# A change to a kernel

A Trainium2 kernel in raw Bass. Each change is traced through the code before it is run; then its result is given, and at the end why.

## The inputs

From the reference program:

~~~python
kernel_name = 'mk_adj_seq_d1_adj_r2_d04b78'
~~~

The reference program's inputs, by name, type and shape:

~~~text
x: float32 [2048, 256]
adj: int32 [2048, 2048]
L0_gnn_Wq: float32 [256, 256]
L0_gnn_bq: float32 [256]
L0_gnn_Wk: float32 [256, 256]
L0_gnn_bk: float32 [256]
L0_gnn_Wv: float32 [256, 256]
L0_gnn_bv: float32 [256]
L0_gnn_Wo: float32 [256, 256]
L0_gnn_bo: float32 [256]
L0_gnn_W1: float32 [1024, 256]
L0_gnn_b1: float32 [1024]
L0_gnn_W2: float32 [256, 1024]
L0_gnn_b2: float32 [256]
L0_gnn_ln1_g: float32 [256]
L0_gnn_ln1_b: float32 [256]
L0_gnn_ln2_g: float32 [256]
L0_gnn_ln2_b: float32 [256]
~~~

## The kernel

This version passes the check below. Parts that the changes do not touch are left out, as marked.

~~~python
from contextlib import ExitStack
import concourse.bass as bass
from concourse import mybir
F32 = mybir.dt.float32
F16 = mybir.dt.float16
BF16 = mybir.dt.bfloat16
I32 = mybir.dt.int32
ALU = mybir.AluOpType
ACT = mybir.ActivationFunctionType
AX = mybir.AxisListType
P = 128
N = 2048
D = 256
H = 8
DK = D // H
FF = 1024
T = N // P
KD = D // P
FB = FF // P
SLOTS = 8
LIST = 16
QUARTER = N // 4
SELF = SLOTS
VIRT = SLOTS + 1
ALLS = SLOTS + 2
SCALE = 1.0 / float(DK) ** 0.5
EPS = 1e-5
MASKED = -1e30
VCOLS = D + 2 * H + 1
BIAS = 5 * D
ADJ_RING = 4
CODE_RING = 4
LAG = 5
OUT_LAG = 6
def build(nc, x, x_t, adj, w_kvq, bias_row, w_o, w_1, b_1, w_2, ln_rows, ln1_columns, out):
    kv_table = nc.dram_tensor("kv_table", (N, 2 * D), F32).ap()
    with ExitStack() as ctx:
        def sb(name, shape, dt=F32):
            return ctx.enter_context(nc.sbuf_tensor(name, shape, dt))
        def sem(name):
            return ctx.enter_context(nc.semaphore(name))
# ... lines 42 to 49 left out
        ones = sb("ones", [P, P])
# ... lines 51 to 53 left out
        before = sb("before", [P, P])
# ... lines 55 to 57 left out
        kv = sb("kv", [P, T, 2 * D])
# ... lines 59 to 61 left out
        count = sb("count", [P, T])
        xt = sb("xt", [P, ADJ_RING, KD, P])
        adj_ring = sb("adj_ring", [P, ADJ_RING, N], I32)
# ... lines 65 to 67 left out
        gath = sb("gath", [P, 2, SLOTS, 2 * D])
        idx_ring = sb("idx_ring", [P, 2, SLOTS], I32)
# ... lines 70 to 84 left out
        small = sb("small", [P, 8, T])
# ... lines 86 to 98 left out
        coded = pv[:].rearrange("p u s d -> p (u s d)")[:, 0:CODE_RING * N // 2].bitcast(F16).rearrange("p (r n) -> p r n", n=N)
        onehot16 = adj_ring[:, 0, 0:N // 2].bitcast(F16).rearrange("p (t n) -> p t n", t=T)
        onehot = adj_ring[:, 1].bitcast(F32).rearrange("p (t n) -> p t n", t=T)
# ... lines 102 to 117 left out
        psum = ctx.enter_context(nc.psum_tensor("psum", [P, 8, 512], F32))
        bank = [psum[:, b] for b in range(8)]
# ... lines 120 to 125 left out
        gathered = [sem(f"gathered{i}") for i in range(2)]
# ... lines 127 to 131 left out
        kv_product = sem("kv_product")
        q_product = sem("q_product")
        kv_stored = sem("kv_stored")
        q_stored = sem("q_stored")
        table_written = sem("table_written")
        diag_cleared = sem("diag_cleared")
        mask_cast = sem("mask_cast")
        coded_ready = sem("coded_ready")
        cands_ready = sem("cands_ready")
# ... lines 141 to 151 left out
        onehot16_ready = sem("onehot16_ready")
        onehot_ready = sem("onehot_ready")
        listed_count = sem("listed_count")
        misses_ready = sem("misses_ready")
        misses_summed = sem("misses_summed")
        flag_ready = sem("flag_ready")
        idx_staged = sem("idx_staged")
        vlist_product = sem("vlist_product")
        vq_product = sem("vq_product")
        vidx_ready = sem("vidx_ready")
        v_step = sem("v_step")
# ... lines 163 to 212 left out
        def wait(eng, s, value):
            if not isinstance(value, int) or value > 0:
                eng.wait_ge(s, value)
        def wait_alone(eng, s, value):
            eng.wait_ge(s, value)
            eng.sem_inc(passed, 1)
        def steps(eng, step):
            for t in range(0, OUT_LAG):
                step(t, t % 2)
            with eng.Fori(OUT_LAG // 2, T // 2) as g:
                t = g * 2
                step(t, 0)
                step(t + 1, 1)
            for t in range(T, T + OUT_LAG):
                step(t, t % 2)
        def on(t, lag):
            return not isinstance(t, int) or 0 <= t - lag < T
        def both_ways(eng, fast, dense):
            eng.wait_ge(flag_ready, 1)
            flag = eng.value_load(flag_i[0:1, 0:1], min_val=0, max_val=1)
            with eng.If(flag < 1):
                fast()
            with eng.Else():
                dense()
        @block.sync
        def _(sp):
            sp.dma_start(wkvq[:], w_kvq.rearrange("(k p) n -> p k n", p=P)).then_inc(weights_in, 16)
            sp.wait_ge(bias_zeroed, 1)
            for r in range(3):
                sp.dma_start(b_raw[32 * r:32 * r + 1, :], bias_row).then_inc(biases_in, 16)
            for r in range(ADJ_RING):
                sp.dma_start(adj_ring[:, r], adj[bass.ts(r, P), :]).then_inc(adj_in[r], 16)
                sp.dma_start(xt[:, r], x_t[r].rearrange("p (k n) -> p k n", k=KD)).then_inc(xt_in[r], 16)
            with sp.Fori(1, T // ADJ_RING) as g:
                i = g * ADJ_RING
                for r in range(ADJ_RING):
                    sp.wait_ge(mask_cast, i + (r + 1 - ADJ_RING))
                    sp.dma_start(adj_ring[:, r], adj[bass.ds((i + r) * P, P), :]).then_inc(adj_in[r], 16)
                    sp.wait_ge(q_product, i + (r + 1 - ADJ_RING))
                    sp.dma_start(xt[:, r], x_t[bass.ds(i + r, 1)].rearrange("t p (k n) -> p (t k) n", k=KD)).then_inc(xt_in[r], 16)
            sp.dma_start(wo[:], w_o.rearrange("(k p) n -> p k n", p=P)).then_inc(late_weights_in, 16)
            sp.dma_start(w1[:], w_1.rearrange("(k p) n -> p k n", p=P)).then_inc(late_weights_in, 16)
            sp.dma_start(w2[:], w_2.rearrange("(k p) n -> p k n", p=P)).then_inc(late_weights_in, 16)
            sp.dma_start(b1[:], b_1).then_inc(late_weights_in, 16)
            sp.dma_start(ln1_cols[:], ln1_columns).then_inc(late_weights_in, 16)
            for r in range(4):
                sp.dma_start(ln[:, r], ln_rows[r:r + 1, :].to_broadcast([P, D])).then_inc(late_weights_in, 16)
            def step(t, u, dense):
                if on(t, 0):
                    wait(sp, r1_ready, t - 1)
                    sp.dma_start(xr[:, u], x[bass.ds(t * P, P), :]).then_inc(xr_in[u], 16)
                    if dense:
                        if isinstance(t, int) and t == 0:
                            sp.wait_ge(vlist_product, 1)
                        wait(sp, d_mask_step, 2 * t)
                        sp.dma_start(adj_ring[:, 0], adj[bass.ds(t * P, P), :]).then_inc(dense_adj_in, 16)
                if on(t, OUT_LAG):
                    sp.wait_ge(out_ready, t - (OUT_LAG - 1))
                    sp.dma_start(out[bass.ds((t - OUT_LAG) * P, P), :], outs[:, u]).then_inc(stored[u], 16)
            both_ways(sp, lambda: steps(sp, lambda t, u: step(t, u, False)),
                      lambda: steps(sp, lambda t, u: step(t, u, True)))
            for u in range(2):
                sp.wait_ge(stored[u], 16 * T // 2)
        @block.gpsimd
        def _(pool):
            nc.gpsimd.memset(b_raw, 0.0).then_inc(bias_zeroed, 1)
            nc.gpsimd.memset(not_eye_i[:], 1).then_inc(pool_consts, 1)
            nc.gpsimd.memset(ones[:], 1.0).then_inc(pool_consts, 1)
            nc.gpsimd.memset(ones_bf[:], 1.0).then_inc(pool_consts, 1)
            nc.gpsimd.memset(eye[:], 0.0).then_inc(pool_consts, 1)
            nc.gpsimd.memset(minus_half[:], -0.5).then_inc(pool_consts, 1)
            nc.gpsimd.memset(table_end[:], float(N)).then_inc(pool_consts, 1)
            nc.gpsimd.iota(lists[:, :, LIST], [[-P, T]], base=N, channel_multiplier=-1,
                           allow_small_or_imprecise_dtypes=True).then_inc(pool_consts, 1)
            pool.wait_ge(pool_consts, 7)
            nc.gpsimd.affine_select(out=not_eye_i[:], in_=not_eye_i[:], compare_op=ALU.not_equal, fill=0.0,
                                    base=0, pattern=[[-1, P]], channel_multiplier=1).then_inc(pool_consts, 1)
            nc.gpsimd.iota(col_no[:], [[-1, N]], base=N, channel_multiplier=0,
                           allow_small_or_imprecise_dtypes=True).then_inc(pool_consts, 1)
            nc.gpsimd.affine_select(out=not_eye[:], in_=ones[:], compare_op=ALU.not_equal, fill=0.0,
                                    base=0, pattern=[[-1, P]], channel_multiplier=1).then_inc(pool_consts, 1)
            nc.gpsimd.affine_select(out=eye[:], in_=eye[:], compare_op=ALU.not_equal, fill=1.0,
                                    base=0, pattern=[[-1, P]], channel_multiplier=1).then_inc(pool_consts, 1)
            nc.gpsimd.affine_select(out=before[:], in_=ones[:], compare_op=ALU.is_gt, fill=0.0,
                                    base=0, pattern=[[1, P]], channel_multiplier=-1).then_inc(pool_consts, 1)
            pool.wait_ge(pool_consts, 12)
            def clear_diagonal(i, r):
                pool.wait_ge(adj_in[r], i * (16 // ADJ_RING) + 16)
                blk = adj_ring[:, r, bass.ds((i + r) * P, P)]
                nc.gpsimd.tensor_tensor(blk, blk, not_eye_i[:], ALU.mult).then_inc(diag_cleared, 1)
            for r in range(ADJ_RING):
                clear_diagonal(0, r)
            pool.wait_ge(bias_step, 6)
            nc.gpsimd.memset(gath[:].rearrange("p u s d -> p (u s d)"), 0.0).then_inc(gath_zeroed, 1)
            with pool.Fori(1, T // ADJ_RING) as g:
                for r in range(ADJ_RING):
                    clear_diagonal(g * ADJ_RING, r)
            for h in range(2):
                pool.wait_ge(mask_cast, T - 1 + h)
                nc.gpsimd.memset(adj_ring[:, 2 + h].bitcast(F32), 0.0).then_inc(gath_v_zeroed, 1)
            pool.wait_ge(table_written, 16 * T)
            pool.wait_ge(gath_zeroed, 1)
            def rows_of(ix, dst, done, slots=range(SLOTS)):
                for s in slots:
                    pool.indirect_dma_start(dst[:, s, :], None, kv_table,
                                            bass.IndirectOffsetOnAxis(ap=ix[:, s:s + 1], axis=0),
                                            bounds_check=N - 1, oob_is_err=False).then_inc(done, 16)
            def gather(t, u):
                wait_alone(pool, idx_staged, t + 1)
                if not isinstance(t, int) or t > 1:
                    wait_alone(pool, pv_ready, t - 1)
                rows_of(idx_ring[:, u], gath[:, u], gathered[u])
            def rstd(t, u, mv, res, mv_sem, var_sem, res_sem):
                wait_alone(pool, mv_sem, t + 1)
                nc.gpsimd.tensor_scalar(res[:, u, 0:1], mv[:, u, 1:2], EPS, None, ALU.add).then_inc(var_sem, 1)
                pool.wait_ge(var_sem, t + 1)
                nc.gpsimd.tensor_tensor(res[:, u, 1:2], res[:, u, 0:1], minus_half[:], ALU.pow).then_inc(res_sem, 1)
            def keep(t, u):
                row = h1keep[:, t % 4] if isinstance(t, int) else h1keep[:, bass.ds(t % 4, 1)].rearrange("p a n -> p (a n)")
                if not isinstance(t, int) or t > 3:
                    wait_alone(pool, r2_ready, t - 3)
                wait_alone(pool, normed, t + 1)
                nc.gpsimd.tensor_tensor(row, xn[:, u], ln[:, 0], ALU.mult).then_inc(h1_scaled, 1)
                wait_alone(pool, h1_scaled, t + 1)
                nc.gpsimd.tensor_tensor(row, row, ln[:, 1], ALU.add).then_inc(h1_kept, 1)
            def step(t, u, dense):
                if not dense and (not isinstance(t, int) or 1 <= t < T - 1):
                    gather(t + 1, 1 - u)
                if on(t, 2):
                    keep(t - 2, u)
                if on(t, 1):
                    rstd(t - 1, 1 - u, mv1, rstd1, mv1_ready, var1_ready, rstd1_ready)
                if on(t, LAG):
                    rstd(t - LAG, 1 - u, mv2, rstd2, mv2_ready, var2_ready, rstd2_ready)
            gather(0, 0)
            wait_alone(pool, idx_staged, 2)
            rows_of(idx_ring[:, 1], gath[:, 1], gathered[1], range(SLOTS // 2))
            pool.wait_ge(gath_v_zeroed, 2)
            pool.wait_ge(vidx_ready, 1)
            rows_of(vidx[:], gath_v, v_gathered)
            rows_of(idx_ring[:, 1], gath[:, 1], gathered[1], range(SLOTS // 2, SLOTS))
            def fast():
                for t in range(0, OUT_LAG):
                    step(t, t % 2, False)
                with pool.Fori(OUT_LAG // 2, (T - 2) // 2) as g:
                    t = g * 2
                    step(t, 0, False)
                    step(t + 1, 1, False)
                for t in range(T - 2, T + OUT_LAG):
                    step(t, t % 2, False)
            both_ways(pool, fast, lambda: steps(pool, lambda t, u: step(t, u, True)))
        @block.tensor
        def _(pe):
            mm, tr = nc.tensor.matmul, nc.tensor.transpose
            def bias(dst, first, at):
                mm(dst, ones_bf[0:96, :], bias_parts[:, at:at + dst.shape[-1]], start=first, stop=False)
            pe.wait_ge(weights_in, 16)
            pe.wait_ge(pool_consts, 12)
            pe.wait_ge(bias_step, 6)
            with pe.Fori(0, T // ADJ_RING) as g:
                i = g * ADJ_RING
                for r in range(ADJ_RING):
                    b = r % 2
                    pe.wait_ge(xt_in[r], i * (16 // ADJ_RING) + 16)
                    pe.wait_ge(kv_stored, i + (r + 1))
                    bias(bank[b], True, 0)
                    for k in range(KD):
                        last = mm(bank[b], xt[:, r, k], wkvq[:, k, 0:2 * D], start=False, stop=k == KD - 1)
                    last.then_inc(kv_product, 1)
                    pe.wait_ge(q_stored, i + (r + 1))
                    bias(bank[2 + b][:, 0:D], True, 2 * D)
                    for k in range(KD):
                        last = mm(bank[2 + b][:, 0:D], xt[:, r, k], wkvq[:, k, 2 * D:3 * D], start=False, stop=k == KD - 1)
                    last.then_inc(q_product, 1)
            pe.wait_ge(overflow_marked, 1)
            mm(bank[7][0:T, 0:P], small[:, 0], ones[:], start=True, stop=True).then_inc(totals_summed, 1)
            mm(bank[6][:, 0:T], before[:], small[:, 0], start=True, stop=False)
            pe.wait_ge(totals_copied, 1)
            mm(bank[6][:, 0:T], vdata[0:T, 0:P], before[0:T, 0:T], start=False, stop=True).then_inc(places_summed, 1)
            pe.wait_ge(onehot16_ready, 1)
            for t in range(T):
                last = mm(bank[5][:, 0:SLOTS + 1], onehot16[:, t], lists[:, t, SLOTS:LIST + 1], start=t == 0, stop=t == T - 1)
            last.then_inc(vlist_product, 1)
            pe.wait_ge(misses_ready, 2)
            mm(bank[4][0:1, 0:2], ones[:, 0:1], small[:, 4, 0:2], start=True, stop=True).then_inc(misses_summed, 1)
            def post(t, u, first=None):
                if on(t, 1):
                    pe.wait_ge(pv_ready, t)
                    if first and on(t, 0):
                        first(t, u)
                    wait(pe, ctx_copied, t - 1)
                    for k in range(KD):
                        for s in range(ALLS):
                            last = mm(bank[1][:, bass.ts(k, P)], pv[:, 1 - u, s, bass.ts(k, P)], eye[:],
                                      start=k == 0 and s == 0, stop=s == ALLS - 1, skip_group_check=True)
                    last.then_inc(ctx_summed, 1)
                if on(t, 1):
                    pe.wait_ge(ctx_copied, t)
                    wait(pe, r1_ready, t - 1)
                    bias(bank[2][:, 0:D], True, 3 * D)
                    for k in range(KD):
                        last = mm(bank[2][:, 0:D], ctx_t[:, k], wo[:, k], start=False, stop=k == KD - 1)
                    last.then_inc(wo_done, 1)
                if u == 1 and on(t, 3):
                    pe.wait_ge(h1_copied, t - 1)
                    for g in range(FB // 2):
                        wait(pe, relu_done, 2 * (t - 3) + g - 1)
                        for j in range(2):
                            for k in range(KD):
                                f = 2 * g + j
                                last = mm(bank[4 + g % 2][:, bass.ts(j, 2 * P)], w1[:, k, bass.ts(f, P)],
                                          h1_t[:, k].rearrange("p a b -> p (a b)"),
                                          start=k == 0 and j == 0, stop=k == KD - 1, skip_group_check=True)
                        last.then_inc(ff1_ready, 1)
                if u == 0 and on(t, 4):
                    pe.wait_ge(relu_done, 2 * (t - 4) + FB // 2)
                    for v in range(2):
                        wait(pe, r2_ready, t - 5 + v)
                        bias(bank[6 + v][:, 0:D], True, 4 * D)
                        for f in range(FB):
                            last = mm(bank[6 + v][:, 0:D], hid[:, f, v], w2[:, f], start=False, stop=f == FB - 1)
                        last.then_inc(ff2_done, 1)
                if on(t, 1):
                    pe.wait_ge(normed, t)
                    wait(pe, h1_copied, t - 1)
                    for k in range(KD):
                        last = tr(bank[3][:, bass.ts(k, P)], xn[:, 1 - u, bass.ts(k, P)], eye[:])
                    last.then_inc(h1_turned, 1)
            def fetch_virtual(t, u):
                pe.wait_ge(turned_ready, t + 1)
                wait(pe, pv_ready, t)
                mm(bank[0][:, 0:VCOLS], turned[:, u], vdata[:], start=True, stop=True).then_inc(merged, 1)
            def fast():
                pe.wait_ge(onehot_ready, 1)
                for t in range(T):
                    last = mm(bank[4][:, 0:D], onehot[:, t], q[:, t], start=t == 0, stop=t == T - 1)
                last.then_inc(vq_product, 1)
                pe.wait_ge(v_done, 1)
                fetch_virtual(0, 0)
                steps(pe, lambda t, u: post(t, u, fetch_virtual))
            def dense():
                def heads(t):
                    if not isinstance(t, int) or t > 1:
                        wait_alone(pe, ctx_copied, t - 1)
                    with pe.Fori(0, H) as h:
                        n = t * H + h
                        k0, m0 = n * 10, n * 14
                        pe.wait_ge(d_staged, k0 + 1)
                        tr(bank[1][0:DK, 0:P], d_q, eye[:]).then_inc(d_product, 1)
                        for c in range(4):
                            pe.wait_ge(d_staged, k0 + 2 + c)
                            for j in range(4):
                                last = tr(bank[1][0:DK, bass.ts(j, P)], d_k[:, 4 * c + j], eye[:])
                            last.then_inc(d_product, 1)
                            pe.wait_ge(d_staged, k0 + 3 + c)
                            mm(bank[0], d_qt, d_t[0:DK], start=True, stop=True).then_inc(d_product, 1)
                        pe.wait_ge(d_exp, n + 1)
                        for c in range(4):
                            if c:
                                pe.wait_ge(d_staged, k0 + 6 + c)
                            for j in range(4):
                                last = tr(bank[1][:, bass.ts(j, P)], d_p[:, bass.ts(4 * c + j, P)], eye[:])
                            last.then_inc(d_product, 1)
                            pe.wait_ge(d_staged, k0 + 7 + c)
                            for j in range(4):
                                m = 4 * c + j
                                last = mm(bank[0][:, 0:DK], d_t[:, bass.ts(j, P)],
                                          kv[:, m, bass.ds(h * DK + D, DK)], start=m == 0, stop=m == T - 1)
                        last.then_inc(d_product, 1)
                def step(t, u):
                    if on(t, 0):
                        heads(t)
                    post(t, u)
                steps(pe, step)
            pe.wait_ge(late_weights_in, 16 * 9)
            both_ways(pe, fast, dense)
        @block.scalar
        def _(act):
            af = nc.scalar.activation
            with act.Fori(0, T // ADJ_RING) as g:
                i = g * ADJ_RING
                for pair in range(0, ADJ_RING, 2):
                    for u in range(2):
                        t, r = i + (pair + u), pair + u
                        act.wait_ge(diag_cleared, t + 1)
                        act.wait_ge(cands_ready, t + 1)
                        af(coded[:, r], adj_ring[:, r], ACT.Sign, accum_out=count[:, bass.ds(t, 1)]).then_inc(mask_cast, 1)
                    for u in range(2):
                        t = i + (pair + u)
                        kv_rows = kv[:, bass.ds(t, 1)].rearrange("p a n -> p (a n)")
                        act.wait_ge(kv_product, t + 1)
                        af(kv_rows, bank[u], ACT.Copy).then_inc(kv_stored, 1)
                        act.wait_ge(q_product, t + 1)
                        af(q[:, bass.ds(t, 1)].rearrange("p a n -> p (a n)"), bank[2 + u][:, 0:D], ACT.Copy).then_inc(q_stored, 1)
                        act.wait_ge(kv_stored, t + 3)
                        act.dma_start(kv_table[bass.ds(t * P, P), :], kv_rows).then_inc(table_written, 16)
            def index(dst, codes, done):
                af(dst, codes, ACT.Identity, bias=table_end[:, 0:1], scale=-1.0).then_inc(done, 1)
            def stage_idx(t, u):
                wait(act, gathered[u], (t - u) * (SLOTS * 8))
                src = lists[:, t, 0:SLOTS] if isinstance(t, int) else lists[:, bass.ds(t, 1), 0:SLOTS].rearrange("p a s -> p (a s)")
                index(idx_ring[:, u], src, idx_staged)
            act.wait_ge(lists_done, 1)
            stage_idx(0, 0)
            stage_idx(1, 1)
            act.wait_ge(vlist_product, 1)
            index(vidx[:], bank[5][:, 0:SLOTS], vidx_ready)
            def ctx_copy(t, u):
                act.wait_ge(ctx_summed, t + 1)
                wait(act, wo_done, t)
                af(ctx_t[:].rearrange("p a b -> p (a b)"), bank[1][:, 0:D], ACT.Copy).then_inc(ctx_copied, 1)
            def relus(t):
                for g in range(FB // 2):
                    act.wait_ge(ff1_ready, 2 * (t - 3) + g + 1)
                    if g == 0:
                        wait(act, ff2_done, t - 3)
                    for j in range(2):
                        f = 2 * g + j
                        last = af(hid[:, f].rearrange("p a b -> p (a b)"), bank[4 + g % 2][:, bass.ts(j, 2 * P)],
                                  ACT.Relu, bias=b1[:, f:f + 1])
                    last.then_inc(relu_done, 1)
            def h1_copy(t, u):
                act.wait_ge(h1_turned, t + 1)
                wait(act, ff1_ready, 2 * (t - u))
                for k in range(KD):
                    last = af(h1_t[:, k, u], bank[3][:, bass.ts(k, P)], ACT.Identity,
                              bias=ln1_cols[:, KD + k:KD + k + 1], scale=ln1_cols[:, k:k + 1])
                last.then_inc(h1_copied, 1)
            def post(t, u):
                if u == 1 and on(t, 3):
                    relus(t)
                if on(t, 1):
                    h1_copy(t - 1, 1 - u)
            def fast():
                act.wait_ge(onehot16_ready, 1)
                af(onehot.rearrange("p t n -> p (t n)"), onehot16.rearrange("p t n -> p (t n)"), ACT.Copy).then_inc(onehot_ready, 1)
                act.wait_ge(v_shifted, 1)
                af(ex[:, 0:SLOTS].rearrange("p s h -> p (s h)"), sc[:, 1, 0:SLOTS].rearrange("p s h -> p (s h)"),
                   ACT.Exp, scale=SCALE).then_inc(v_exp, 1)
                def step(t, u):
                    if on(t, 1):
                        ctx_copy(t - 1, 1 - u)
                    if on(t, 0):
                        act.wait_ge(shifted, t + 1)
                        af(ex[:].rearrange("p s h -> p (s h)"), sc[:, u].rearrange("p s h -> p (s h)"),
                           ACT.Exp, scale=SCALE).then_inc(exp_done, 1)
                    if not isinstance(t, int) or t < T - 2:
                        stage_idx(t + 2, u)
                    post(t, u)
                for t in range(0, OUT_LAG):
                    step(t, t % 2)
                with act.Fori(OUT_LAG // 2, (T - 2) // 2) as g:
                    t = g * 2
                    step(t, 0)
                    step(t + 1, 1)
                for t in range(T - 2, T + OUT_LAG):
                    step(t, t % 2)
            def dense():
                def step(t, u):
                    if on(t, 0):
                        with act.Fori(0, H) as h:
                            act.wait_ge(d_max, t * H + h + 1)
                            af(d_p, d_sc, ACT.Exp, bias=mx[:, 0:1], scale=SCALE, accum_out=lsum[:, 0:1]).then_inc(d_exp, 1)
                    if on(t, 1):
                        ctx_copy(t - 1, 1 - u)
                    post(t, u)
                steps(act, step)
            act.wait_ge(late_weights_in, 16 * 9)
            both_ways(act, fast, dense)
        @block.vector
        def _(dve):
            v = nc.vector
            v.memset(small[:, 7, 1:2], 0.0).then_inc(kv_stored, 2)
            v.memset(small[:, 7, 2:3], 0.0).then_inc(q_stored, 2)
            v.memset(small[:, 7, 3:4], 0.0).then_inc(cands_ready, CODE_RING)
            dve.wait_ge(biases_in, 48)
            v.tensor_copy(b_hi, b_raw).then_inc(bias_step, 1)
# ... lines 590 to 596 left out
            v.tensor_tensor(bias_parts[64:96, :], b_rest[64:96], b_mid[64:96], ALU.subtract).then_inc(bias_step, 1)
            def first_8(i, pair, u):
                wait_alone(dve, cands_ready, i + (u + 1 + CODE_RING))
                v.max(top[:, u, 0:8], cand[:, pair + u]).then_inc(tops_ready, 1)
            def without_them(i, pair, u):
                wait_alone(dve, tops_ready, i + (u + 1))
                v.match_replace(cand_rest[:, u], top[:, u, 0:8], cand[:, pair + u], 0.0).then_inc(rest_ready, 1)
            def second_8(i, u):
                wait_alone(dve, rest_ready, i + (u + 1))
                v.max(top[:, u, 8:16], cand_rest[:, u]).then_inc(listed, 1)
            def keep_lists(i):
                dve.wait_ge(listed, i + 2)
                v.tensor_copy(lists[:, bass.ds(i, 2), 0:LIST], top[:]).then_inc(lists_done, 1)
            def code(i, pair, u):
                dve.wait_ge(mask_cast, i + (u + 1))
                v.tensor_tensor(coded[:, pair + u], coded[:, pair + u], col_no[:], ALU.mult).then_inc(coded_ready, 1)
            def candidates(pair, u, c):
                return v.max(cand[:, pair + u, bass.ts(c, 8)], coded[:, pair + u, bass.ts(c, QUARTER)])
            def scan(i, pair, others):
                code(i, pair, 0)
                code(i, pair, 1)
                wait_alone(dve, coded_ready, i + 1)
                for c in range(4):
                    last = candidates(pair, 0, c)
                    if c == 3:
                        last.then_inc(cands_ready, 1)
                    if others and c < 2:
                        first_8(i - 2, 2 - pair, c)
# ... lines 625 to 627 left out
                for c in range(4):
                    last = candidates(pair, 1, c)
                    if c == 3:
                        last.then_inc(cands_ready, 1)
                    if others and c < 2:
                        second_8(i - 2, c)
# ... lines 634 to 649 left out
            dve.wait_ge(lists_done, T // 2)
            v.tensor_scalar(small[:, 0], lists[:, :, SLOTS], 0.0, None, ALU.is_gt).then_inc(overflow_marked, 1)
            v.tensor_scalar(small[:, 6], lists[:, :, SLOTS], 0.0, -1.0, ALU.is_gt, ALU.mult).then_inc(overflow_marked, 1)
            present = prod[:, 0, 0:T * LIST].rearrange("p (t s) -> p t s", s=LIST)
            v.tensor_scalar(present, lists[:, :, 0:LIST], 0.0, None, ALU.is_gt).then_inc(listed_count, 1)
            dve.wait_ge(totals_summed, 1)
            v.tensor_copy(vdata[0:T, 0:P], bank[7][0:T, 0:P]).then_inc(totals_copied, 1)
            dve.wait_ge(listed_count, 1)
            v.tensor_reduce(small[:, 1], present, AX.X, ALU.add).then_inc(listed_count, 1)
            v.tensor_reduce(small[:, 4, 1:2], small[:, 0], AX.X, ALU.add).then_inc(misses_ready, 1)
            dve.wait_ge(places_summed, 1)
            dve.wait_ge(overflow_marked, 2)
            v.scalar_tensor_tensor(out=small[:, 3], in0=bank[6][:, 0:T], scalar=float(N), in1=small[:, 6],
                                   op0=ALU.subtract, op1=ALU.mult).then_inc(place_ready, 1)
            dve.wait_ge(place_ready, 1)
            v.tensor_tensor(onehot16, col_no[:, 0:P].unsqueeze(1).to_broadcast([P, T, P]),
                            small[:, 3].unsqueeze(2).to_broadcast([P, T, P]), ALU.is_equal).then_inc(onehot16_ready, 1)
            dve.wait_ge(listed_count, 2)
            v.tensor_tensor(small[:, 2], count[:], small[:, 1], ALU.not_equal).then_inc(listed_count, 1)
            dve.wait_ge(listed_count, 3)
            v.tensor_reduce(small[:, 4, 0:1], small[:, 2], AX.X, ALU.add).then_inc(misses_ready, 1)
            v.tensor_scalar(mask[:], lists[:, :, 0:SLOTS], 0.0, MASKED, ALU.is_equal, ALU.mult).then_inc(v_step, 1)
            dve.wait_ge(misses_summed, 1)
            v.tensor_scalar(small[0:1, 5, 0:1], bank[4][0:1, 0:1], 0.0, None, ALU.is_gt).then_inc(v_step, 1)
            v.tensor_scalar(small[0:1, 5, 1:2], bank[4][0:1, 1:2], float(P), None, ALU.is_gt).then_inc(v_step, 1)
            dve.wait_ge(v_step, 3)
            v.tensor_tensor(flag_i[:], small[0:1, 5, 0:1], small[0:1, 5, 1:2], ALU.max).then_inc(flag_ready, 1)
            def ln1_add(t, u):
                dve.wait_ge(wo_done, t + 1)
                dve.wait_ge(xr_in[u], (t - u) * 8 + 16)
                v.tensor_tensor(r1[:, u], bank[2][:, 0:D], xr[:, u], ALU.add).then_inc(r1_ready, 1)
            def ln1_stats(t, u):
                dve.wait_ge(r1_ready, t + 1)
                v.bn_stats(stats[:, 0], r1[:, u]).then_inc(stats1, 1)
            def ln1_mean(t, u):
                wait_alone(dve, stats1, t + 1)
                v.bn_aggr(mv1[:, u], stats[:, 0]).then_inc(mv1_ready, 1)
            def ln1_norm(t, u):
                dve.wait_ge(rstd1_ready, t + 1)
                wait(dve, h1_turned, t - 1)
                wait(dve, h1_scaled, t - 1)
                v.tensor_scalar(xn[:, u], r1[:, u], mv1[:, u, 0:1], rstd1[:, u, 1:2], ALU.subtract, ALU.mult).then_inc(normed, 1)
            def ln2_add(t, u):
                row = h1keep[:, t % 4] if isinstance(t, int) else h1keep[:, bass.ds(t % 4, 1)].rearrange("p a n -> p (a n)")
                dve.wait_ge(ff2_done, t + 1)
                dve.wait_ge(h1_kept, t + 1)
                v.tensor_tensor(r2[:, u], bank[6 + u][:, 0:D], row, ALU.add).then_inc(r2_ready, 1)
            def ln2_stats(t, u):
                dve.wait_ge(r2_ready, t + 1)
                v.bn_stats(stats[:, 1], r2[:, u]).then_inc(stats2, 1)
            def ln2_mean(t, u):
                wait_alone(dve, stats2, t + 1)
                v.bn_aggr(mv2[:, u], stats[:, 1]).then_inc(mv2_ready, 1)
            def ln2_half(t, u):
                dve.wait_ge(rstd2_ready, t + 1)
                wait(dve, out_ready, t)
                v.scalar_tensor_tensor(out=lntmp[:], in0=r2[:, u], scalar=mv2[:, u, 0:1], in1=ln[:, 2],
                                       op0=ALU.subtract, op1=ALU.mult).then_inc(half2, 1)
            def ln2_out(t, u):
                wait(dve, stored[u], (t - u) * 8)
                dve.wait_ge(half2, t + 1)
                v.scalar_tensor_tensor(out=outs[:, u], in0=lntmp[:], scalar=rstd2[:, u, 1:2], in1=ln[:, 3],
                                       op0=ALU.mult, op1=ALU.add).then_inc(out_ready, 1)
            def turn(t, u):
                wait(dve, merged, t - 1)
                src = col_no[:, bass.ts(t, P)] if isinstance(t, int) else col_no[:, bass.ds(t * P, P)]
                v.tensor_scalar(turned[:, u], src, vlist[:, SLOTS:SLOTS + 1], None, ALU.is_equal).then_inc(turned_ready, 1)
            def tile_of(a, t, *rest):
                if isinstance(t, int):
                    return a[(slice(None), t) + rest]
                return a[(slice(None), bass.ds(t, 1)) + rest].rearrange("p a n -> p (a n)")
            def products(t, u):
                dve.wait_ge(gathered[u], (t - u) * (SLOTS * 8) + 16 * SLOTS)
                qt = tile_of(q, t)
                v.tensor_tensor(prod[:, SELF], qt, tile_of(kv, t, slice(0, D)), ALU.mult)
                v.tensor_tensor(prod[:, 0:SLOTS], gath[:, u, :, 0:D], qt.unsqueeze(1).to_broadcast([P, SLOTS, D]), ALU.mult).then_inc(prods_ready, 1)
            def scores(t, u):
                dve.wait_ge(prods_ready, t + 1)
                v.tensor_reduce(sc[:, u, 0:SLOTS + 1].rearrange("p s h -> p (s h)"),
                                prod[:].rearrange("p s (h d) -> p (s h) d", d=DK), AX.X, ALU.add).then_inc(scores_ready, 1)
            def virtual_absent(t, u):
                dve.wait_ge(merged, t + 1)
                v.tensor_scalar(absent[:], bank[0][:, VCOLS - 1:VCOLS], -MASKED, MASKED, ALU.mult, ALU.add).then_inc(absent_ready, 1)
            def virtual_max(t, u):
                dve.wait_ge(absent_ready, t + 1)
                v.tensor_scalar(sc[:, u, VIRT], bank[0][:, D:D + H], absent[:, 0:1], None, ALU.add).then_inc(masked_scores, 1)
            def mask_scores(t, u):
                dve.wait_ge(scores_ready, t + 1)
                v.tensor_tensor(sc[:, u, 0:SLOTS], sc[:, u, 0:SLOTS],
                                tile_of(mask, t).unsqueeze(2).to_broadcast([P, SLOTS, H]), ALU.add).then_inc(masked_scores, 1)
            def maximum(t, u):
                dve.wait_ge(masked_scores, t * 2 + 2)
                v.tensor_reduce(mx[:], sc[:, u].rearrange("p s h -> p h s"), AX.X, ALU.max).then_inc(max_ready, 1)
            def shift(t, u):
                dve.wait_ge(max_ready, t + 1)
                v.tensor_tensor(sc[:, u], sc[:, u], mx[:].unsqueeze(1).to_broadcast([P, ALLS, H]), ALU.subtract).then_inc(shifted, 1)
            def virtual_sum(t, u):
                dve.wait_ge(exp_done, t + 1)
                v.tensor_tensor(ex[:, VIRT], ex[:, VIRT], bank[0][:, D + H:D + 2 * H], ALU.mult).then_inc(virtual_scaled, 1)
            def sums(t, u):
                dve.wait_ge(virtual_scaled, t + 1)
                v.tensor_reduce(lsum[:], ex[:].rearrange("p s h -> p h s"), AX.X, ALU.add).then_inc(sums_ready, 1)
            def inverse(t, u):
                dve.wait_ge(sums_ready, t + 1)
                v.reciprocal(rinv[:], lsum[:]).then_inc(inverse_ready, 1)
            def weights(t, u):
                dve.wait_ge(inverse_ready, t + 1)
                v.tensor_tensor(wts[:], ex[:], rinv[:].unsqueeze(1).to_broadcast([P, ALLS, H]), ALU.mult).then_inc(weights_ready, 1)
# ... lines 758 to 767 left out
            def step(t, u):
                w = 1 - u
                now, ln1, ln2, ln2_end = on(t, 0), on(t, 1), on(t, LAG), on(t, OUT_LAG)
                if not isinstance(t, int) or t < T - 1:
                    turn(t + 1, w)
                if not isinstance(t, int) or 0 < t < T:
                    products(t, u)
                    scores(t, u)
                if now:
                    virtual_absent(t, u)
                    mask_scores(t, u)
                if ln2:
                    ln2_add(t - LAG, w)
                if now:
                    virtual_max(t, u)
                if ln2:
                    ln2_stats(t - LAG, w)
                if now:
                    maximum(t, u)
                if ln2:
                    ln2_mean(t - LAG, w)
                if ln2_end:
                    ln2_half(t - OUT_LAG, u)
                if now:
                    shift(t, u)
                if ln2_end:
                    ln2_out(t - OUT_LAG, u)
                if now:
                    virtual_sum(t, u)
                if ln1:
                    ln1_add(t - 1, w)
                if now:
                    sums(t, u)
                if ln1:
                    ln1_stats(t - 1, w)
                if now:
                    inverse(t, u)
                if ln1:
                    ln1_mean(t - 1, w)
                if now:
                    weights(t, u)
                    weigh(t, u)
                if ln1:
                    ln1_norm(t - 1, w)
            def fast():
                dve.wait_ge(vidx_ready, 1)
                v.tensor_copy(vlist[:], bank[5][:, 0:SLOTS + 1]).then_inc(v_step, 1)
                dve.wait_ge(v_step, 4)
                v.tensor_scalar(vmask[:], vlist[:, 0:SLOTS], 0.0, MASKED, ALU.is_equal, ALU.mult).then_inc(v_step, 1)
                turn(0, 0)
                dve.wait_ge(vq_product, 1)
                v.tensor_copy(vq[:], bank[4][:, 0:D]).then_inc(v_step, 1)
                products(0, 0)
                scores(0, 0)
                vsc = sc[:, 1, 0:SLOTS]
                dve.wait_ge(v_gathered, 16 * SLOTS)
                dve.wait_ge(v_step, 6)
                dve.wait_ge(scores_ready, 1)
                v.tensor_tensor(prod[:, 0:SLOTS], gath_v[:, :, 0:D], vq[:].unsqueeze(1).to_broadcast([P, SLOTS, D]), ALU.mult).then_inc(v_step, 1)
                dve.wait_ge(v_step, 7)
                v.tensor_reduce(vsc.rearrange("p s h -> p (s h)"),
                                prod[:, 0:SLOTS].rearrange("p s (h d) -> p (s h) d", d=DK), AX.X, ALU.add).then_inc(v_step, 1)
                dve.wait_ge(v_step, 8)
                v.tensor_tensor(vsc, vsc, vmask[:].unsqueeze(2).to_broadcast([P, SLOTS, H]), ALU.add).then_inc(v_step, 1)
                dve.wait_ge(v_step, 9)
                v.tensor_reduce(vdata[:, D:D + H], vsc.rearrange("p s h -> p h s"), AX.X, ALU.max).then_inc(v_step, 1)
                dve.wait_ge(v_step, 10)
                v.tensor_tensor(vsc, vsc, vdata[:, D:D + H].unsqueeze(1).to_broadcast([P, SLOTS, H]), ALU.subtract).then_inc(v_shifted, 1)
                v.memset(vdata[:, VCOLS - 1:VCOLS], 1.0).then_inc(v_step, 1)
                dve.wait_ge(v_exp, 1)
                v.tensor_reduce(vdata[:, D + H:D + 2 * H], ex[:, 0:SLOTS].rearrange("p s h -> p h s"), AX.X, ALU.add).then_inc(v_step, 1)
                dve.wait_ge(v_step, 12)
                v.reciprocal(rinv[:], vdata[:, D + H:D + 2 * H]).then_inc(v_step, 1)
                dve.wait_ge(v_step, 13)
                v.tensor_tensor(wts[:, 0:SLOTS], ex[:, 0:SLOTS], rinv[:].unsqueeze(1).to_broadcast([P, SLOTS, H]), ALU.mult).then_inc(v_step, 1)
                dve.wait_ge(v_step, 14)
                v.tensor_tensor(pv[:, 0, 0:SLOTS].rearrange("p s (h d) -> p s h d", d=DK),
                                gath_v[:, :, D:2 * D].rearrange("p s (h d) -> p s h d", d=DK),
                                wts[:, 0:SLOTS].unsqueeze(3).to_broadcast([P, SLOTS, H, DK]), ALU.mult).then_inc(v_step, 1)
                dve.wait_ge(v_step, 15)
                v.tensor_reduce(vdata[:, 0:D], pv[:, 0, 0:SLOTS].rearrange("p s d -> p d s"), AX.X, ALU.add).then_inc(v_done, 1)
                for t in range(0, OUT_LAG):
                    step(t, t % 2)
                with dve.Fori(OUT_LAG // 2, (T - 2) // 2) as g:
                    t = g * 2
                    step(t, 0)
                    step(t + 1, 1)
                for t in range(T - 2, T + OUT_LAG):
                    step(t, t % 2)
            def dense():
                dve.wait_ge(v_gathered, 16 * SLOTS)
                v.memset(pv[:].rearrange("p u s d -> p (u s d)"), 0.0).then_inc(v_step, 1)
                dve.wait_ge(v_step, 4)
                def attend(t, u):
                    dve.wait_ge(dense_adj_in, t * 16 + 16)
                    v.tensor_scalar(d_mask, adj_ring[:, 0], 0.0, MASKED, ALU.is_equal, ALU.mult).then_inc(d_mask_step, 1)
                    dve.wait_ge(d_mask_step, t * 2 + 1)
                    blk = d_mask[:, bass.ds(t * P, P)]
                    v.tensor_tensor(blk, blk, not_eye[:], ALU.mult).then_inc(d_mask_step, 1)
                    wait_alone(dve, d_mask_step, t * 2 + 2)
                    if not isinstance(t, int) or t > 1:
                        wait_alone(dve, ctx_summed, t - 1)
                    with dve.Fori(0, H) as h:
                        n = t * H + h
                        k0, m0 = n * 10, n * 14
                        v.tensor_copy(d_k, kv[:, :, bass.ds(h * DK, DK)])
                        qh = q[:, bass.ds(t, 1), bass.ds(h * DK, DK)].rearrange("p a n -> p (a n)")
                        v.tensor_copy(d_q, qh).then_inc(d_staged, 1)
                        dve.wait_ge(d_product, m0 + 1)
                        v.tensor_copy(d_qt, bank[1][0:DK, 0:P]).then_inc(d_staged, 1)
                        for c in range(4):
                            dve.wait_ge(d_product, m0 + 2 + 2 * c)
                            v.tensor_copy(d_t[0:DK], bank[1][0:DK]).then_inc(d_staged, 1)
                            dve.wait_ge(d_product, m0 + 3 + 2 * c)
                            last = v.tensor_tensor(d_sc[:, bass.ts(c, 512)], bank[0], d_mask[:, bass.ts(c, 512)], ALU.add)
                        last.then_inc(d_inv, 1)
                        dve.wait_ge(d_inv, n * 3 + 1)
                        v.tensor_reduce(rinv[:, 0:1], d_sc, AX.X, ALU.max).then_inc(d_inv, 1)
                        dve.wait_ge(d_inv, n * 3 + 2)
                        v.tensor_scalar(mx[:, 0:1], rinv[:, 0:1], -SCALE, None, ALU.mult).then_inc(d_max, 1)
                        dve.wait_ge(d_exp, n + 1)
                        v.reciprocal(rinv[:, 1:2], lsum[:, 0:1]).then_inc(d_inv, 1)
                        for c in range(4):
                            dve.wait_ge(d_product, m0 + 10 + c)
                            v.tensor_copy(d_t, bank[1]).then_inc(d_staged, 1)
                        dve.wait_ge(d_product, m0 + 14)
                        dve.wait_ge(d_inv, n * 3 + 3)
                        v.tensor_scalar(pv[:, u, 0, bass.ds(h * DK, DK)], bank[0][:, 0:DK], rinv[:, 1:2], None, ALU.mult).then_inc(d_done, 1)
                    dve.wait_ge(d_done, t * H + H)
                    v.memset(absent[:], 0.0).then_inc(pv_ready, 1)
                def step(t, u):
                    if on(t, 0):
                        attend(t, u)
                    if on(t, 1):
                        ln1_add(t - 1, 1 - u)
                        ln1_stats(t - 1, 1 - u)
                        ln1_mean(t - 1, 1 - u)
                    if on(t, LAG):
                        ln2_add(t - LAG, 1 - u)
                        ln2_stats(t - LAG, 1 - u)
                        ln2_mean(t - LAG, 1 - u)
                    if on(t, OUT_LAG):
                        ln2_half(t - OUT_LAG, u)
                        ln2_out(t - OUT_LAG, u)
                    if on(t, 1):
                        ln1_norm(t - 1, 1 - u)
                steps(dve, step)
            dve.wait_ge(late_weights_in, 16 * 9)
            dve.wait_ge(q_stored, T + 2)
            dve.wait_ge(kv_stored, T + 2)
            both_ways(dve, fast, dense)
def kernel(**inputs):
# ... lines 920 to 940 left out
    for name, v in laid.items():
        v = np.ascontiguousarray(v)
        arrays[f"in_{name}_dram"] = v
        args.append(nc.dram_tensor(f"in_{name}_dram", v.shape, mb.dt.from_np(v.dtype), kind="ExternalInput").ap())
    out = nc.dram_tensor("out_0_dram", (2048, 256), mb.dt.float32, kind="ExternalOutput").ap()
# ... lines 946 to 949 left out
~~~

## The check

Each version is built for the chip and then run in the instruction-level simulator with its race detector on. The run must end, and the outputs must be finite and agree with the reference within bounds. A version can fail by a data race, a semaphore race, a deadlock, NaN or inf, wrong values, a read of memory that it has not written, or a refusal by the build. The simulator fills memory that was never written with NaN and refuses most reads of bytes that still belong to an earlier tile. The race detector takes semaphore waits and drains, with what follows from them, as order. Queue order serves between TensorE's matmuls and transposes, except in the row-tile case below; on another engine it does not order a compute instruction's write after an earlier compute instruction's read, whatever the distance. It also counts as data races, when nothing orders them, two engines on one PSUM bank and 32-partition quadrant, reads included; two matmuls from different row tiles of one tiling mode into one bank and quadrant; and two Pool instructions in which different Q7 cores both read or both write the same 16 partitions, the cores being counted from each operand's start partition. A wait on an engine's compute instruction covers its earlier compute instructions. Most reads of SBUF or PSUM bytes last written under another tensor's name are refused, padding included.

## Change 1, to the kernel above

~~~diff
--- before.py
+++ after.py
@@ -312,8 +312,8 @@
                 nc.gpsimd.memset(adj_ring[:, 2 + h].bitcast(F32), 0.0).then_inc(gath_v_zeroed, 1)
             pool.wait_ge(table_written, 16 * T)
             pool.wait_ge(gath_zeroed, 1)
-            def rows_of(ix, dst, done, slots=range(SLOTS)):
-                for s in slots:
+            def rows_of(ix, dst, done):
+                for s in range(SLOTS):
                     pool.indirect_dma_start(dst[:, s, :], None, kv_table,
                                             bass.IndirectOffsetOnAxis(ap=ix[:, s:s + 1], axis=0),
                                             bounds_check=N - 1, oob_is_err=False).then_inc(done, 16)
@@ -345,12 +345,10 @@
                 if on(t, LAG):
                     rstd(t - LAG, 1 - u, mv2, rstd2, mv2_ready, var2_ready, rstd2_ready)
             gather(0, 0)
-            wait_alone(pool, idx_staged, 2)
-            rows_of(idx_ring[:, 1], gath[:, 1], gathered[1], range(SLOTS // 2))
             pool.wait_ge(gath_v_zeroed, 2)
             pool.wait_ge(vidx_ready, 1)
             rows_of(vidx[:], gath_v, v_gathered)
-            rows_of(idx_ring[:, 1], gath[:, 1], gathered[1], range(SLOTS // 2, SLOTS))
+            gather(1, 1)
             def fast():
                 for t in range(0, OUT_LAG):
                     step(t, t % 2, False)
@@ -394,7 +392,11 @@
                 last = mm(bank[5][:, 0:SLOTS + 1], onehot16[:, t], lists[:, t, SLOTS:LIST + 1], start=t == 0, stop=t == T - 1)
             last.then_inc(vlist_product, 1)
             pe.wait_ge(misses_ready, 2)
-            mm(bank[4][0:1, 0:2], ones[:, 0:1], small[:, 4, 0:2], start=True, stop=True).then_inc(misses_summed, 1)
+            mm(bank[3][0:1, 0:2], ones[:, 0:1], small[:, 4, 0:2], start=True, stop=True).then_inc(misses_summed, 1)
+            pe.wait_ge(onehot_ready, 1)
+            for t in range(T):
+                last = mm(bank[4][:, 0:D], onehot[:, t], q[:, t], start=t == 0, stop=t == T - 1)
+            last.then_inc(vq_product, 1)
             def post(t, u, first=None):
                 if on(t, 1):
                     pe.wait_ge(pv_ready, t)
@@ -443,10 +445,6 @@
                 wait(pe, pv_ready, t)
                 mm(bank[0][:, 0:VCOLS], turned[:, u], vdata[:], start=True, stop=True).then_inc(merged, 1)
             def fast():
-                pe.wait_ge(onehot_ready, 1)
-                for t in range(T):
-                    last = mm(bank[4][:, 0:D], onehot[:, t], q[:, t], start=t == 0, stop=t == T - 1)
-                last.then_inc(vq_product, 1)
                 pe.wait_ge(v_done, 1)
                 fetch_virtual(0, 0)
                 steps(pe, lambda t, u: post(t, u, fetch_virtual))
@@ -489,23 +487,31 @@
         @block.scalar
         def _(act):
             af = nc.scalar.activation
-            with act.Fori(0, T // ADJ_RING) as g:
+            def casts(i, pair):
+                for u in range(2):
+                    act.wait_ge(diag_cleared, i + (u + 1))
+                    act.wait_ge(cands_ready, i + (u + 1))
+                    af(coded[:, pair + u], adj_ring[:, pair + u], ACT.Sign,
+                       accum_out=count[:, bass.ds(i + u, 1)]).then_inc(mask_cast, 1)
+            def projected(i):
+                for u in range(2):
+                    kv_rows = kv[:, bass.ds(i + u, 1)].rearrange("p a n -> p (a n)")
+                    act.wait_ge(kv_product, i + (u + 1))
+                    af(kv_rows, bank[u], ACT.Copy).then_inc(kv_stored, 1)
+                    act.wait_ge(q_product, i + (u + 1))
+                    af(q[:, bass.ds(i + u, 1)].rearrange("p a n -> p (a n)"), bank[2 + u][:, 0:D], ACT.Copy).then_inc(q_stored, 1)
+                    act.wait_ge(kv_stored, i + (u + 3))
+                    act.dma_start(kv_table[bass.ds((i + u) * P, P), :], kv_rows).then_inc(table_written, 16)
+            casts(0, 0)
+            with act.Fori(0, T // ADJ_RING - 1) as g:
                 i = g * ADJ_RING
-                for pair in range(0, ADJ_RING, 2):
-                    for u in range(2):
-                        t, r = i + (pair + u), pair + u
-                        act.wait_ge(diag_cleared, t + 1)
-                        act.wait_ge(cands_ready, t + 1)
-                        af(coded[:, r], adj_ring[:, r], ACT.Sign, accum_out=count[:, bass.ds(t, 1)]).then_inc(mask_cast, 1)
-                    for u in range(2):
-                        t = i + (pair + u)
-                        kv_rows = kv[:, bass.ds(t, 1)].rearrange("p a n -> p (a n)")
-                        act.wait_ge(kv_product, t + 1)
-                        af(kv_rows, bank[u], ACT.Copy).then_inc(kv_stored, 1)
-                        act.wait_ge(q_product, t + 1)
-                        af(q[:, bass.ds(t, 1)].rearrange("p a n -> p (a n)"), bank[2 + u][:, 0:D], ACT.Copy).then_inc(q_stored, 1)
-                        act.wait_ge(kv_stored, t + 3)
-                        act.dma_start(kv_table[bass.ds(t * P, P), :], kv_rows).then_inc(table_written, 16)
+                casts(i + 2, 2)
+                projected(i)
+                casts(i + 4, 0)
+                projected(i + 2)
+            casts(T - 2, 2)
+            projected(T - 4)
+            projected(T - 2)
             def index(dst, codes, done):
                 af(dst, codes, ACT.Identity, bias=table_end[:, 0:1], scale=-1.0).then_inc(done, 1)
             def stage_idx(t, u):
@@ -517,6 +523,7 @@
             stage_idx(1, 1)
             act.wait_ge(vlist_product, 1)
             index(vidx[:], bank[5][:, 0:SLOTS], vidx_ready)
+            af(onehot.rearrange("p t n -> p (t n)"), onehot16.rearrange("p t n -> p (t n)"), ACT.Copy).then_inc(onehot_ready, 1)
             def ctx_copy(t, u):
                 act.wait_ge(ctx_summed, t + 1)
                 wait(act, wo_done, t)
@@ -544,8 +551,6 @@
                 if on(t, 1):
                     h1_copy(t - 1, 1 - u)
             def fast():
-                act.wait_ge(onehot16_ready, 1)
-                af(onehot.rearrange("p t n -> p (t n)"), onehot16.rearrange("p t n -> p (t n)"), ACT.Copy).then_inc(onehot_ready, 1)
                 act.wait_ge(v_shifted, 1)
                 af(ex[:, 0:SLOTS].rearrange("p s h -> p (s h)"), sc[:, 1, 0:SLOTS].rearrange("p s h -> p (s h)"),
                    ACT.Exp, scale=SCALE).then_inc(v_exp, 1)
@@ -670,8 +675,8 @@
             v.tensor_reduce(small[:, 4, 0:1], small[:, 2], AX.X, ALU.add).then_inc(misses_ready, 1)
             v.tensor_scalar(mask[:], lists[:, :, 0:SLOTS], 0.0, MASKED, ALU.is_equal, ALU.mult).then_inc(v_step, 1)
             dve.wait_ge(misses_summed, 1)
-            v.tensor_scalar(small[0:1, 5, 0:1], bank[4][0:1, 0:1], 0.0, None, ALU.is_gt).then_inc(v_step, 1)
-            v.tensor_scalar(small[0:1, 5, 1:2], bank[4][0:1, 1:2], float(P), None, ALU.is_gt).then_inc(v_step, 1)
+            v.tensor_scalar(small[0:1, 5, 0:1], bank[3][0:1, 0:1], 0.0, None, ALU.is_gt).then_inc(v_step, 1)
+            v.tensor_scalar(small[0:1, 5, 1:2], bank[3][0:1, 1:2], float(P), None, ALU.is_gt).then_inc(v_step, 1)
             dve.wait_ge(v_step, 3)
             v.tensor_tensor(flag_i[:], small[0:1, 5, 0:1], small[0:1, 5, 1:2], ALU.max).then_inc(flag_ready, 1)
             def ln1_add(t, u):
@@ -815,10 +820,10 @@
                 dve.wait_ge(v_step, 4)
                 v.tensor_scalar(vmask[:], vlist[:, 0:SLOTS], 0.0, MASKED, ALU.is_equal, ALU.mult).then_inc(v_step, 1)
                 turn(0, 0)
+                products(0, 0)
+                scores(0, 0)
                 dve.wait_ge(vq_product, 1)
                 v.tensor_copy(vq[:], bank[4][:, 0:D]).then_inc(v_step, 1)
-                products(0, 0)
-                scores(0, 0)
                 vsc = sc[:, 1, 0:SLOTS]
                 dve.wait_ge(v_gathered, 16 * SLOTS)
                 dve.wait_ge(v_step, 6)
~~~

### Trace

1. Diff, in order.
- Pool: `rows_of` loses its `slots` argument. The split gather of tile 1 becomes `gather(1, 1)`, after the vlist gathers (`idx_ring[:, 1]`, `gath[:, 1]`, `gathered[1]`).
- TensorE: the misses product goes from `bank[4][0:1, 0:2]` to `bank[3][0:1, 0:2]`. The `vq_product` matmuls (`onehot`, `q`, bank 4) move before the branch, for both paths.
- ScalarE: the cast/projection loop is software-pipelined with `casts` and `projected` (`coded`, `count`, `kv`, `q`, banks 0-3). The `onehot` copy moves before the branch and drops `wait_ge(onehot16_ready, 1)`.
- VectorE: the flag reads move to bank 3. `products(0, 0)` and `scores(0, 0)` precede the `vq` copy.

2. Pool gather. Does tile 1 still receive the same counts? `gather(1, 1)` does `wait_alone(pool, idx_staged, 2)`, skips the `pv_ready` wait since t is 1, and issues 8 DMAs of +16, so `gathered[1]` reaches 128. `stage_idx(3, 1)` waits (3-1)*64 = 128. The number of `wait_alone` calls is unchanged (one replaced by one). `vidx_ready` comes from `vlist_product`, which needs nothing of gather 1, so there is no cycle. The prior zeroing of `gath` is waited through `gath_zeroed`.

3. ScalarE loop: is each tile covered once? `casts(0,0)` does tiles 0, 1. Trip g=0: casts 2,3; projected 0,1; casts 4,5; projected 2,3. Trip g=2 (i=8): casts 10,11; projected 8,9; casts 12,13; projected 10,11. The tail does casts 14,15, then projected 12,13 and 14,15. Ring slots: `casts(i+4,0)` uses slots 0,1 and `casts(i+2,2)` slots 2,3, which match the tile mod 4. Each of `mask_cast`, `kv_stored` and `q_stored` gains 16.

4. Could the earlier casts deadlock? Cast 4 needs `diag_cleared` 5 and `cands_ready` 5. The load of slot 0 waits `mask_cast` 1. Slot 1's load sits behind the xt load that waits `q_product` 1, and TensorE can do products 0 and 1 on the initial `q_stored` 2. Casts 6,7 need SP past `q_product` 3. Product 2 needs `q_stored` 3, meaning copy 0, and `projected(0)` is issued before them. `cands_ready` for cast 5 is 6, which is the initial 4 plus the scans of tiles 0,1, and those need only `mask_cast` 2. At the end, casts 14,15 need SP past `q_product` 11, and projected 8,9 and 10,11 are already issued. The loop advances.

5. Bank reuse inside the loop: product t waits `kv_stored` t+1, that is copy t-2, from the same bank. `projected(i)` uses banks 0,1 and 2,3 by u, matching `b = r % 2` since i is even. This holds.

6. The new write to bank 3. Who touched bank 3 last? `projected(14)` with u=1 reads `bank[2 + u][:, 0:D]`, bank 3, for tile 15, and that copy takes `q_stored` to 2+16 = 18. TensorE's last loop wait on that semaphore is `pe.wait_ge(q_stored, i + (r + 1))` with i=12, r=3: value 16, covering copies through tile 13. Next, TensorE waits on `overflow_marked`, `totals_copied`, `onehot16_ready` and `misses_ready` 2, all raised by VectorE.

7. Does VectorE carry the last copy transitively? Before these increments its printed waits are `lists_done`, `listed`, `tops_ready`, `rest_ready`, `coded_ready`, `cands_ready`, `overflow_marked`, `place_ready`, `listed_count` (its own), `mask_cast` up to 16 (ScalarE), `biases_in` (SP's loads), and `totals_summed`, `places_summed` (TensorE). The ScalarE instruction raising `mask_cast` to 16 is in `casts(T - 2, 2)`, queued before `projected(T - 4)` and `projected(T - 2)`. It covers only ScalarE work before it, so not the tile 15 copy. VectorE's `dve.wait_ge(q_stored, T + 2)` stands after `flag_ready`, too late because the flag itself needs `misses_summed`. Biases and constants add nothing.

8. So `mm(bank[3][0:1, 0:2], ...)` and the tile 15 `af(q..., bank[3][:, 0:D])` have no ordering path in the printed lines. They overlap in bytes, partition 0 columns 0-1, and in bank and quadrant. The PSUM page of the Trainium skill says two engines on one bank and quadrant at once collide, reads included. Bank 4, used before, was never touched by the projection loop, so the old version needed no such wait. Left-out VectorE lines 590-596, 625-627 and 634-649 cannot be seen; the late `q_stored` wait argues against an earlier one. The following VectorE reads of bank 3 inherit the same gap.

9. The `onehot` copy without its wait: `act.wait_ge(vlist_product, 1)` precedes it, and TensorE raised that after `pe.wait_ge(onehot16_ready, 1)`, so the data is ordered. The write into `adj_ring[:, 1]` follows the tile 13 cast read, closed through `mask_cast` 16, VectorE and that same chain.

10. The moved vq matmuls read all of `q`. `onehot_ready` is raised by a ScalarE instruction after every q copy, so `q` is complete for TensorE. They write bank 4, which the flag no longer uses. Later bank 4 writes are TensorE's own, with VectorE's `vq` copy before `v_done`, so the fast path is sound.

11. Dense path: ScalarE now reads `onehot16`, in `adj_ring[:, 0]`, unconditionally. SP's dense load of that slot waits `flag_ready` and `vlist_product` 1. Neither covers `onehot_ready`, because `misses_summed` is raised before TensorE waits on it. This is a second race, real only if the drawn adjacency takes the dense branch; the inputs do not show that.

12. VectorE reorder: `products(0, 0)` waits `gathered[0]` 128, issued early. `v_step` still goes 4, 5, 6 before `wait_ge(v_step, 6)`. The later `prod` rewrite waits `scores_ready` 1. The `present` reads of `prod` were waited by `listed_count` 2.

13. Weighing: the bank 3 reuse is unordered on every schedule and in both branches, and is met before the flag. The dense-slot race is conditional. No deadlock or count error was found. The forecast is a data race, between TensorE's misses product and ScalarE's last q copy on bank 3; the remaining doubt is an unseen VectorE wait.

Verdict before the run: it fails with a data race (chance of passing: 10 in 100).

### Result

The version failed with a data race.

~~~text
PsumBankConflict: PSUM bank conflict (core 0): PE WRITE(psum) and the earlier Activation READ(psum) both use PSUM bank 3, partitions 0-31, and nothing orders them: the earlier instruction is Activation instruction #63 and engine PE is only synchronized with Activation instructions through #57.
Prior Instruction I-3963 : ACT Activation wait:S[q_product]>=16 out=[dt.float32@q_set+3840:[[4096, 128], [1, 256]]] in=[dt.float32@psum_set+1536:[[4096, 128], [1, 256]], 0, 1, 0] func=ActivationFunctionType.Copy  update:S[q_stored]++1
Current Instruction I-1220 :  PE Matmult wait:S[misses_ready]>=2 out=[dt.float32@psum_set+1536:[[4096, 1], [1, 2]]] in=[dt.float32@small_set+64:[[128, 128], [1, 2]], dt.float32@ones_set:[[128, 128], [1, 1]]] start_tensor_calc=True stop_tensor_calc=True tile_size=(128, 32) tile_position=(0, 0)  update:S[misses_summed]++1
~~~

## Trying a fix

Steps 6 to 8 found it: I-3963, Activation #63, is tile 15's q copy reading bank 3; I-1220 is TensorE's misses product, synchronized only through #57. It needs `q_stored` 18. Step 11's dense-slot gap is mended too, with `vq_product` on the load.

~~~diff
--- before.py
+++ after.py
@@ -264,5 +264,5 @@
                     if dense:
                         if isinstance(t, int) and t == 0:
-                            sp.wait_ge(vlist_product, 1)
+                            sp.wait_ge(vq_product, 1)
                         wait(sp, d_mask_step, 2 * t)
                         sp.dma_start(adj_ring[:, 0], adj[bass.ds(t * P, P), :]).then_inc(dense_adj_in, 16)
@@ -393,4 +393,5 @@
             last.then_inc(vlist_product, 1)
             pe.wait_ge(misses_ready, 2)
+            pe.wait_ge(q_stored, T + 2)
             mm(bank[3][0:1, 0:2], ones[:, 0:1], small[:, 4, 0:2], start=True, stop=True).then_inc(misses_summed, 1)
             pe.wait_ge(onehot_ready, 1)
~~~

The two initial increments and sixteen copies make `q_stored` exactly 18, and no copy needs the misses product, so the wait orders bank 3 without a cycle. `vq_product` follows `onehot_ready` and `vlist_product`, so the first dense load follows both one-hot reads. It is raised without the flag. The remaining risk is an alias in the left-out lines, likely around the earlier `products(0, 0)`. Chance of passing: 87 in 100.

The patched version passed the check.

The run confirms that the wait for 18 closes the bank 3 conflict and adds no deadlock; the patched version was not run on a chip. The patch cures the fault and keeps the change. It gives up overlap: the misses product waits for the last q copy, and the first dense load for the whole moved product, where step 11 asked only for `onehot_ready`. No run tested the dense-load hunk alone, and nothing printed shows that the inputs reach it.

## Why change 1 failed

The deciding rule is in the message and in the Trainium skill's PSUM page: two engines may not use one bank and quadrant at once, reads included. Before the change the misses product wrote bank 4, which the projections never touch, so no wait for the last copy was needed. A chip can raise `PSUM_COLLISION` and corrupt q if the two meet; the bytes overlap as well.

The trace in hindsight. The trace's forecast was right, and steps 6 to 8 decided it. Step 8 left open the unprinted VectorE lines; the message shows that nothing there supplied the order. Step 11's second race, on `adj_ring[:, 0]` in the dense branch, is closed in the patched version by `sp.wait_ge(vq_product, 1)`; whether the check would have reported it was not run. Step 10 called only the fast path sound and did not examine the moved product's read of `adj_ring[:, 1]` against the dense buffers, whose layout is left out. The same wait orders that read before VectorE's first mask write, which waits for the dense load.

To carry over. When a product moves to another PSUM bank, find the last read or write of that bank and quadrant by each other engine, and look for a wait that orders it before the product, either directly or through a third engine. For a direct wait, compare the semaphore value that the last use raises, initial credit included, with the highest value the writer has waited for; a ring's loop waits can stop short of the last tiles.
